# A change to a kernel

A Trainium2 kernel in raw Bass. Each change is traced through the code before it is run; then its result is given, and at the end why.

## The inputs

From the reference program:

~~~python
kernel_name = 'mk_macaron_d2_jaxref_r8_5c6e75'
~~~

The reference program's inputs, by name, type and shape:

~~~text
L0_attn_x: float32 [8, 512, 128]
L0_attn_A: float32 [32, 32]
L0_attn_Bm: float32 [32, 32]
L0_attn_C: float32 [128, 32]
L0_attn_D: float32 [128]
L0_attn_W_in: float32 [32, 128]
L0_attn_b_in: float32 [32]
L0_ffn_gate_w: float32 [8, 128]
L0_ffn_w1: float32 [8, 128, 512]
L0_ffn_b1: float32 [8, 512]
L0_ffn_w2: float32 [8, 512, 128]
L0_ffn_b2: float32 [8, 128]
L1_attn_w_qkv: float32 [128, 384]
L1_attn_w_out: float32 [128, 128]
L1_ffn_ln_gamma: float32 [128]
L1_ffn_ln_beta: float32 [128]
L1_ffn_mu: float32 [128, 16, 16]
L1_ffn_scale: float32 [1]
L1_ffn_w1: float32 [16, 128, 32]
L1_ffn_b1: float32 [16, 32]
L1_ffn_w2: float32 [16, 32, 128]
L1_ffn_b2: float32 [16, 128]
~~~

## The kernel

This version passes the check below. Parts that the changes do not touch are left out, as marked.

~~~python
from contextlib import ExitStack
import concourse.bass as bass
import numpy as np
from concourse import mybir
F32 = mybir.dt.float32
BF16 = mybir.dt.bfloat16
I32 = mybir.dt.int32
ALU = mybir.AluOpType
ACT = mybir.ActivationFunctionType
AX = mybir.AxisListType
P = 128
B, S, D = 8, 512, 128
T = B * S // P
TB = S // P
N = 32
NJ = P // N
LEVELS = 9
E, F = 8, 512
FC = F // P
ROWS = T + E - 1
# ... lines 21 to 25 left out
STACK = DH * len(Q_PART)
# ... lines 27 to 34 left out
C_ALL = C_ONE + 256
R_COS, R_SIN, R_MQ, R_MK, R_ALL = 0, S, 2 * S, 2 * S + P, 2 * S + 2 * P
def shape_constants():
# ... lines 38 to 40 left out
    c[:, C_EM:C_EM + E * T] = np.repeat(np.arange(E) - E, T)
# ... lines 42 to 65 left out
class Chain:
    def __init__(self, engine, sem, n=0):
        self.engine, self.sem, self.n = engine, sem, n
    def mark(self, instruction):
        instruction.then_inc(self.sem, 1)
        self.n += 1
    def sync(self):
        self.engine.wait_ge(self.sem, self.n)
    def __call__(self, instruction):
        self.mark(instruction)
        self.sync()
def build(nc, a, consts, rotary, out, xhat_dram, yrow_dram, stages="fsf"):
    ctx = ExitStack()
    with ctx:
        def sb(name, shape, dt=F32):
            return ctx.enter_context(nc.sbuf_tensor(name, shape, dt))
        def sem(name):
            return ctx.enter_context(nc.semaphore(name))
        psum = ctx.enter_context(nc.psum_tensor("psum", [P, 8 * 512], F32))
        bank = [psum[:, 512 * i:512 * i + 512] for i in range(8)]
        psum_pair = [psum[:, 1024 * i + 1024:1024 * i + 2048] for i in range(2)]
        x = sb("x", [P, T, D])
        cst = sb("cst", [P, C_ALL])
        ident = cst[:, C_ID:C_ID + P]
# ... lines 90 to 95 left out
        xh = sb("xh", [P, 8, D])
# ... lines 97 to 108 left out
        w1 = arena2[:, 0:4096].rearrange("p (e f) -> p e f", e=E)
        w2 = arena2[:, 4096:8192].rearrange("p (e c d) -> p e c d", e=E, c=FC)
        b1rows = arena2[:, 8192:10240].bitcast(BF16)
        b2rows = arena2[:, 10240:10752].bitcast(BF16)
# ... lines 113 to 115 left out
        gateT = sb("gateT", [P, E])
        gate_rows = arena4[0:E, 6400:6400 + D]
        r_log = carve(arena4, 0, (E, T))
        r_exp = carve(arena4, 256, (E, T))
        r_eq = carve(arena4, 512, (E, T))
        r_one = carve(arena4, 768, (E, T))
        r_onebf = carve(arena4, 5840, (E, T), BF16)
        r_tot = carve(arena4, 1024, (E, T))
        r_scan = carve(arena4, 1280, (E, T))
        r_t = carve(arena4, 1536, (8, T))
        r_e = sb("r_e", [P, 8, E])
        r_ti = sb("r_ti", [P, 3, T], I32)
        r_ei = sb("r_ei", [P, 2, E], I32)
        expert_cmp = carve(arena4, 5248, (ROWS, E))[0:1]
# ... lines 130 to 137 left out
        xg = carve(arena4, 1792, (AHEAD, D))
# ... lines 139 to 141 left out
        yg = carve(arena4, 4864, (3, D))
        yback = arena[:, 0:T * D].rearrange("p (t d) -> p t d", t=T)
        win_rows = arena3[0:N, 9600:9728]
        win_z = carve(arena3, 8448, (NJ, P))
        bm_rows = carve(arena3, 9472, (NJ, N))[0:N]
        bm_diag = arena3[:, 9216:9344]
        c_rows = carve(arena3, 9344, (NJ, N))
        c_diag = carve(arena3, 7936, (NJ, D))
        b_in = sb("b_in", [P, 1])
        d_rep = arena3[:, 9728:9856]
        a_pow = carve(arena3, 6144, (LEVELS, 64 + P))
        a_powT = carve(arena3, 8960, (2, P))
# ... lines 154 to 157 left out
        gamma = sb("gamma", [P, D])
        beta = sb("beta", [P, D])
        mscale = sb("mscale", [P, 1])
        mw1 = sb("mw1", [P, ME, MH])
        mw2 = sb("mw2", [P, MG, D])
        mb1 = sb("mb1", [P, MG])
        mb2 = sb("mb2", [P, 2, D])
        xn = carve(arena3, 0, (T, D))
        square = carve(arena4, 0, (8, D))
# ... lines 167 to 170 left out
        slot_in = carve(arena2, 10240, (2, D))
# ... lines 172 to 185 left out
        wqkv = sb("wqkv", [P, 3 * D])
        wqk = sb("wqk", [P, 4, P])
        wout = sb("wout", [P, D])
        q_stack = [carve(arena, 4096 * i, (H, S), BF16) for i in range(2)]
        k_stack = [carve(arena2, 4096 * i, (H, S), BF16) for i in range(2)]
        prob_e = [carve(arena3, TB * E_LEN * i, (TB, E_LEN)) for i in range(2)]
        v_aug = [carve(arena4, 2048 * i, (TB, H, 32)) for i in range(2)]
        o_t = [carve(arena4, 4096 + 2048 * i, (TB, S)) for i in range(2)]
        raw = sb("raw", [P, 2, S])
        rope = carve(arena2, 8192, (2, S))
        cut = sb("cut", [P, 2, 3, S], BF16)
        neg_m = sb("neg_m", [P, 2, TB, H])
        m_left = sb("m_left", [P, TB, DH])
        m_cut = sb("m_cut", [P, 2, TB, 3, H // 2], BF16)
        m_rows = carve(arena2, 10240, (2, S), BF16)[0:3 * H // 2]
        o_den = sb("o_den", [P, H])
        o_tok = carve(arena2, 9216, (TB, D))
        o_hd = arena2[:, 9728:9728 + S]
        attw_in, att_w = sem("attw_in"), sem("att_w")
        mixw_in, mix_set = sem("mixw_in"), [sem(f"mix_set{i}") for i in range(4)]
        x_in = [sem(f"x_in{i}") for i in range(4)]
        cst_in, w1_in, w2_in, bias_in, biasrow_in = (sem(n) for n in (
            "cst_in", "w1_in", "w2_in", "bias_in", "biasrow_in"))
# ... lines 209 to 215 stand in the diff
            if "a" in stages:
                sp.dma_start(rot[:], rotary).then_inc(attw_in, 16)
                sp.dma_start(wqkv[:], a["L1_attn_w_qkv"]).then_inc(attw_in, 16)
                sp.dma_start(wout[:], a["L1_attn_w_out"]).then_inc(attw_in, 16)
            if "m" in stages:
                sp.dma_start(mu[:], a["L1_ffn_mu"].rearrange("d e s -> d (e s)")).then_inc(mixw_in, 16)
                sp.dma_start(gamma[:], a["L1_ffn_ln_gamma"].partition_broadcast(P)).then_inc(mixw_in, 16)
                sp.dma_start(beta[:], a["L1_ffn_ln_beta"].partition_broadcast(P)).then_inc(mixw_in, 16)
                sp.dma_start(mscale[:], a["L1_ffn_scale"].partition_broadcast(P)).then_inc(mixw_in, 16)
                sp.dma_start(mw1[:], a["L1_ffn_w1"].rearrange("e d h -> d e h")).then_inc(mixw_in, 16)
                for q in range(MG):
                    sp.dma_start(mw2[MH * q:MH * q + MH], a["L1_ffn_w2"].rearrange("(g q) h d -> q h g d", q=MG)[q]).then_inc(mixw_in, 16)
                    sp.dma_start(mb1[MH * q:MH * q + MH], a["L1_ffn_b1"].rearrange("(g q) h -> q h g", q=MG)[q],
                                 allow_slow_non_contiguous=True).then_inc(mixw_in, 16)
                for e in range(ME):
                    h, r = e // 8, MS * (e % 8)
# ... lines 232 to 238 stand in the diff
                mix_loads(sp)
                return
            sp.dma_start(bsplit[:, 0, 0, :], a["L0_ffn_b1"].rearrange("e f -> (e f)").rearrange("(p i) -> p i", p=P)).then_inc(bias_in, 16)
            sp.dma_start(bsplit[:, 1, 0, 0:8], a["L0_ffn_b2"].rearrange("e f -> (e f)").rearrange("(p i) -> p i", p=P)).then_inc(bias_in, 16)
            mix_loads(sp)
            sp.dma_start(w1[:], a["L0_ffn_w1"].rearrange("e d f -> d e f")).then_inc(w1_in, 16)
            sp.wait_ge(bias_cut, 1)
            sp.wait_ge(rows_zeroed, 2)
            for r in range(3):
# ... lines 248 to 253 stand in the diff
                for j in range(NJ):
                    act.dma_start(bm_rows[:, j, :], a["L0_attn_Bm"]).then_inc(scanw_in, 16)
                    act.dma_start(c_rows[:, j, :], a["L0_attn_C"]).then_inc(scanw_in, 16)
                    act.dma_start(b_in[N * j:N * j + N, :], a["L0_attn_b_in"].rearrange("(n o) -> n o", o=1)).then_inc(scanw_in, 16)
                act.dma_start(d_rep[:], a["L0_attn_D"].partition_broadcast(P)).then_inc(scanw_in, 16)
                act.wait_ge(zeroed, 1)
                for j in range(NJ):
                    act.dma_start(a_pow[N * j:N * j + N, 0, 64 + N * j:64 + N * j + N], a["L0_attn_A"]).then_inc(a_in, 16)
            if "f" in stages:
                act.dma_start(w2[:], a["L0_ffn_w2"].rearrange("e (c f) d -> f e c d", f=P)).then_inc(w2_in, 16)
        def setup_gpsimd(pool):
            if "f" in stages:
                pool.memset(b1rows[:], 0.0).then_inc(rows_zeroed, 1)
                pool.memset(b2rows[:], 0.0).then_inc(rows_zeroed, 1)
            pool.memset(a_pow[:], 0.0).then_inc(zeroed, 1)
            pool.memset(win_z[:], 0.0)
            pool.memset(bm_diag[:], 0.0)
            pool.memset(c_diag[:], 0.0).then_inc(zeroed, 1)
        def setup_vector(dve, chain):
            dve.wait_ge(cst_in, 16)
            nc.vector.tensor_copy(tri[:], cst[:, C_TRI:C_TRI + P])
            nc.vector.tensor_copy(iota_bf[:], cst[:, C_IOTA:C_IOTA + P])
            nc.vector.memset(ones_bf[:], 1.0)
            chain(nc.vector.memset(ones3[:], 0.0))
            nc.vector.memset(ones3[0:3, :], 1.0).then_inc(bf_ready, 1)
            if "f" in stages:
                dve.wait_ge(bias_in, 32)
            for w, n in ((0, 32), (1, 8)) if "f" in stages else ():
                v, left = bsplit[:, w, 0, 0:n], bsplit[:, w, 1, 0:n]
                part = [bparts[:, w, r, 0:n] for r in range(3)]
                chain(nc.vector.tensor_copy(part[0], v))
                chain(nc.vector.tensor_tensor(left, v, part[0], ALU.subtract))
                chain(nc.vector.tensor_copy(part[1], left))
                chain(nc.vector.tensor_tensor(part[2], left, part[1], ALU.subtract))
            dve.sem_inc(bias_cut, 1)
# ... lines 289 to 327 stand in the diff
        stats_chain = Chain(None, sem("stats_v"))
        taken = set()
        def stats_take(dve, n, g):
            if n == len(stages) or ("take", n, g) in taken:
                return
            taken.add(("take", n, g))
            stats_chain.engine = dve
            if n == 0:
                dve.wait_ge(x_in[g], 16)
            else:
                dve.wait_ge(x_done[n], GT * g + GT)
            for t in range(GT * g, GT * g + GT):
                nc.vector.bn_stats(half_stats[:, t, :], x[:, t, :]).then_inc(stat_sem, 1)
            dve.wait_ge(stat_sem, T * n + GT * g + GT)
            c = slice(GT * g, GT * g + GT)
            me, m2e, mo, m2o = (half_stats[:, c, k] for k in (1, 2, 4, 5))
            nc.vector.tensor_tensor(st[:, 2, c], me, mo, ALU.add)
            nc.vector.tensor_tensor(st[:, 3, c], me, mo, ALU.subtract)
            stats_chain(nc.vector.tensor_tensor(st[:, 4, c], m2e, m2o, ALU.add))
            nc.vector.tensor_scalar(mean[:, c], st[:, 2, c], 0.5, None, ALU.mult)
            stats_chain(nc.vector.scalar_tensor_tensor(st[:, 5, c], st[:, 3, c], float(P // 4), st[:, 3, c], ALU.mult, ALU.mult))
            stats_chain(nc.vector.tensor_tensor(st[:, 6, c], st[:, 4, c], st[:, 5, c], ALU.add))
            scale, shift = ((1.0 + EPS) / P, EPS * EPS) if stages[n] == "m" else (1.0 / P, EPS)
            nc.vector.tensor_scalar(st[:, 7, c], st[:, 6, c], scale, shift, ALU.mult, ALU.add).then_inc(var_sem, 1)
        def stats_root(act, n, g):
            if n == len(stages) or ("root", n, g) in taken:
                return
            taken.add(("root", n, g))
            c = slice(GT * g, GT * g + GT)
            act.wait_ge(var_sem, GROUPS * n + g + 1)
            nc.scalar.activation(st[:, 8, c], st[:, 7, c], ACT.Sqrt).then_inc(root_sem, 1)
        def stats_finish(dve, n, g):
            if n == len(stages) or ("finish", n, g) in taken:
                return
            taken.add(("finish", n, g))
            c = slice(GT * g, GT * g + GT)
# ... lines 364 to 372 left out
        def normalise_scalar(act, n, s, at, copy_to, stored=None, stored_at=None):
            def tiles(g):
                act.wait_ge(ready_sem, GROUPS * n + g + 1)
                for r in range(GT):
# ... lines 377 to 380 left out
                    t = slice(GT * g + r, GT * g + r + 1)
                    nc.scalar.activation(xh[:, r, :], x[:, GT * g + r, :], ACT.Identity, bias=shift_by[:, t],
                                         scale=rstd[:, t]).then_inc(s["normed"], 1)
                for h in range(2):
                    act.wait_ge(s["turned"], at["turned"] + GT * g + TB * h + TB)
                    nc.scalar.copy(xT[:, h, :], bank[h][:]).then_inc(s["xT_ready"], 1)
            stats_root(act, n, 0)
            for g in range(1, GROUPS):
                stats_root(act, n, g)
                tiles(g - 1)
            tiles(GROUPS - 1)
        FFN_COUNTS = dict(v=0, normed=T, turned=T, xT_ready=B, gated=B, log_ready=1, exp_ready=1,
                          one_ready=1, ranked=1, hot_ready=1, inverted=1, rows_ready=1, expert_ready=1, g_turned=ROWS,
                          xgT=ROWS, h_mm=ROWS, h_relu=ROWS, h_turned=ROWS, hT_ready=ROWS, y_mm=ROWS, y_ready=ROWS)
        RING_COUNTS = dict(stored=[16 * 4] * 2, gathered=[16 * len(range(i, ROWS, AHEAD)) for i in range(AHEAD)],
                           scattered=[16 * len(range(i, ROWS, 3)) for i in range(3)], back=[16] * 4)
        ffn_sems = {k: sem(f"f_{k}") for k in FFN_COUNTS}
        ffn_rings = {k: [sem(f"f_{k}{i}") for i in range(len(v))] for k, v in RING_COUNTS.items()}
        chains = {"f": 0, "m": 0}
        def ffn(n):
            s, at = ffn_sems, {k: v * stages[:n].count("f") for k, v in FFN_COUNTS.items()}
            stored, gathered, scattered, back = (ffn_rings[k] for k in RING_COUNTS)
            for k, counts in RING_COUNTS.items():
                at[k] = [v * stages[:n].count("f") for v in counts]
            def sync(sp):
                rows = xhat_dram.rearrange("(t p) d -> p t d", p=P)
                with sp.Fori(0, 4) as i:
                    for h in range(2):
                        sp.wait_ge(s["normed"], at["normed"] + 8 * i + 4 * h + 4)
                        sp.dma_start(rows[:, bass.ds(8 * i + 4 * h, 4), :], xh[:, 4 * h:4 * h + 4, :]).then_inc(stored[h], 16)
                for q in range(3):
                    sp.wait_ge(scattered[q], at["scattered"][q] + 16 * (ROWS // 3))
                for q in range(4):
                    sp.dma_start(yback[:, 8 * q:8 * q + 8, :],
                                 yrow_dram.rearrange("(t p) d -> p t d", p=P)[:, 8 * q:8 * q + 8, :]).then_inc(back[q], 16)
            def vector(dve):
                chain = Chain(dve, s["v"], chains["f"])
                dve.wait_ge(s["gated"], at["gated"] + B)
                chain(nc.vector.tensor_copy(r_log[:], bank[2][:, 0:T * E].rearrange("p (t e) -> p e t", e=E)))
                by_token = lambda v: v.rearrange("p e t -> p t e")
                over_e = lambda v: v.unsqueeze(1).to_broadcast([P, E, T])
                over_t = lambda v: v.unsqueeze(2).to_broadcast([P, E, T])
                top, esum, prob, first, dest, lane, row = (r_t[:, k, :] for k in range(7))
                em = cst[:, C_EM:C_EM + E * T].rearrange("p (e t) -> p e t", e=E)
                chain(nc.vector.tensor_reduce(top, by_token(r_log[:]), AX.X, ALU.max))
                nc.vector.tensor_tensor(r_exp[:], r_log[:], over_e(top), ALU.subtract).then_inc(s["log_ready"], 1)
                chain(nc.vector.tensor_tensor(r_eq[:], r_log[:], over_e(top), ALU.is_equal))
                chain(nc.vector.tensor_tensor(r_scan[:], r_eq[:], em, ALU.mult))
                chain(nc.vector.tensor_reduce(first, by_token(r_scan[:]), AX.X, ALU.min))
                chain(nc.vector.tensor_tensor(r_one[:], em, over_e(first), ALU.is_equal))
                nc.vector.tensor_copy(r_onebf[:], r_one[:]).then_inc(s["one_ready"], 1)
                dve.wait_ge(s["exp_ready"], at["exp_ready"] + 1)
                chain(nc.vector.tensor_reduce(esum, by_token(r_log[:]), AX.X, ALU.add))
                chain(nc.vector.reciprocal(prob, esum))
                chain(nc.vector.tensor_scalar(prob, prob, 0.5, None, ALU.mult))
                dve.wait_ge(s["ranked"], at["ranked"] + 1)
                chain(nc.vector.tensor_copy(r_tot[:], bank[3][:, 256:512].rearrange("p (e t) -> p e t", e=E)))
                flat = lambda v: v.rearrange("p e t -> p (e t)")
                one = cst[:, C_ONE:C_ONE + 256]
# ... lines 440 to 445 left out
                nc.vector.tensor_tensor_scan(tiles_to, one[:, 0:E], tiles, 0.0, ALU.mult, ALU.add)
                chain(nc.vector.tensor_tensor_scan(cnt_to, one[:, 0:E], cnt, 0.0, ALU.mult, ALU.add))
# ... lines 448 to 464 left out
                ramp = cst[:, C_TILE:C_TILE + ROWS].unsqueeze(1).to_broadcast([P, T, ROWS])
                tcol = cst[:, C_TCOL:C_TCOL + T].unsqueeze(2).to_broadcast([P, T, ROWS])
                chain(nc.vector.tensor_tensor(tile_hot[:, 2], ramp, row.unsqueeze(2).to_broadcast([P, T, ROWS]), ALU.is_equal))
                nc.vector.tensor_tensor(tile_hot[:, 0], tile_hot[:, 2], tcol, ALU.mult)
                nc.vector.tensor_scalar(tile_hot[:, 1], tile_hot[:, 2], cst[:, C_P1:C_P1 + 1], None, ALU.mult).then_inc(s["hot_ready"], 1)
                ends = r_e[0:1, 2, :].unsqueeze(1).to_broadcast([1, ROWS, E])
                tile_no = cst[0:1, C_TILE:C_TILE + ROWS].unsqueeze(2).to_broadcast([1, ROWS, E])
                chain(nc.vector.tensor_tensor(expert_cmp[:], ends, tile_no, ALU.is_le))
                chain(nc.vector.tensor_reduce(expert_f[:], expert_cmp[:], AX.X, ALU.add))
                nc.vector.tensor_scalar(expert_of[:], expert_f[:], float(E - 1), None, ALU.min).then_inc(s["expert_ready"], 1)
# ... lines 475 to 485 left out
                def result(j, k, used):
                    dve.wait_ge(s["y_mm"], at["y_mm"] + j + 1)
                    if later(used):
                        dve.wait_ge(scattered[k % 3], at["scattered"][k % 3] + used)
                    nc.vector.tensor_copy(yg[:, k % 3, :], bank[6 + k % 2][:, 0:D]).then_inc(s["y_ready"], 1)
                def six(i):
                    for k in range(6):
                        hidden(6 * i + k + 1, k + 1)
                        result(6 * i + k, k, 16 * (2 * i + k // 3))
                hidden(0, 0)
                peeled(dve, 0, 6, six)
                for j in range(36, ROWS):
                    if j + 1 < ROWS:
                        hidden(j + 1, j + 1)
                    result(j, j, 16 * (j // 3))
                for g in range(GROUPS):
                    dve.wait_ge(back[g], at["back"][g] + 16)
                    for t in range(GT * g, GT * g + GT):
                        nc.vector.scalar_tensor_tensor(x[:, t, :], yback[:, t, :], prob[:, t:t + 1], x[:, t, :],
                                                       ALU.mult, ALU.add).then_inc(x_done[n + 1], 1)
                    stats_after(dve, n + 1, g)
            def scalar(act):
# ... lines 508 to 513 stand in the diff
                def relu(j, k):
                    act.wait_ge(s["h_mm"], at["h_mm"] + j + 1)
                    nc.scalar.activation(hid[:, k % 2, :], bank[2 + k % 2][:], ACT.Relu).then_inc(s["h_relu"], 1)
                tokens(0, 0)
                with act.Fori(0, 6) as i:
                    for k in range(6):
                        tokens(6 * i + k + 1, k + 1)
                        relu(6 * i + k, k)
                for j in range(36, ROWS):
                    if j + 1 < ROWS:
                        tokens(j + 1, j + 1)
                    relu(j, j)
            def tensor(pe):
                if n == stages.index("f"):
                    pe.wait_ge(placed_w, 1)
                with pe.Fori(0, 4) as i:
                    for h in range(2):
                        for k in range(TB):
                            pe.wait_ge(s["normed"], at["normed"] + 8 * i + 4 * h + k + 1)
                            pe.transpose(bank[h][:, k * P:k * P + P], xh[:, 4 * h + k, :], ident).then_inc(s["turned"], 1)
                    for h in range(2):
                        pe.wait_ge(s["xT_ready"], at["xT_ready"] + 2 * i + h + 1)
                        for k in range(TB):
                            last = pe.matmul(bank[2][:, bass.ds((8 * i + 4 * h + k) * E, E)], xT[:, h, k * P:k * P + P],
                                             gateT[:], start=True, stop=True)
                        last.then_inc(s["gated"], 1)
                pe.wait_ge(bf_ready, 1)
                pe.wait_ge(s["one_ready"], at["one_ready"] + 1)
# ... lines 542 to 547 stand in the diff
                last.then_inc(s["inverted"], 1)
                pe.wait_ge(s["rows_ready"], at["rows_ready"] + 1)
                pe.wait_ge(s["expert_ready"], at["expert_ready"] + 1)
                pe.wait_ge(w1_in, 16)
                pe.wait_ge(w2_in, 16)
                pe.wait_ge(biasrow_in, 16 * 6)
                def turn_in(j, k, have):
                    pe.wait_ge(gathered[k % AHEAD], at["gathered"][k % AHEAD] + have)
                    pe.transpose(bank[k % 2][:, 0:P], xg[:, k % AHEAD, :], ident).then_inc(s["g_turned"], 1)
                def up(j, k):
                    e = pe.value_load(expert_of[0:1, bass.ds(j, 1)], min_val=0, max_val=E - 1)
                    pe.wait_ge(s["xgT"], at["xgT"] + j + 1)
                    pe.matmul(bank[2 + k % 2][:], ones3[:], b1rows[:, bass.ds(e * F, F)], start=True, stop=False)
                    pe.matmul(bank[2 + k % 2][:], xgT[:, k % 2, :], w1[:, bass.ds(e, 1), :], start=False, stop=True).then_inc(s["h_mm"], 1)
                def turn_hidden(j, k):
                    pe.wait_ge(s["h_relu"], at["h_relu"] + j + 1)
                    for c in range(FC):
                        last = pe.transpose(bank[4 + k % 2][:, c * P:c * P + P], hid[:, k % 2, c * P:c * P + P], ident)
                    last.then_inc(s["h_turned"], 1)
                def down(j, k):
                    e = pe.value_load(expert_of[0:1, bass.ds(j, 1)], min_val=0, max_val=E - 1)
                    pe.wait_ge(s["hT_ready"], at["hT_ready"] + j + 1)
                    if later(j):
                        pe.wait_ge(s["y_ready"], at["y_ready"] + j)
                    pe.matmul(bank[6 + k % 2][:, 0:D], ones3[:], b2rows[:, bass.ds(e * D, D)], start=True, stop=False)
                    for c in range(FC):
                        last = pe.matmul(bank[6 + k % 2][:, 0:D], hidT[:, k % 2, c, :], w2[:, bass.ds(e, 1), c, :],
# ... lines 575 to 612 left out
        def scan(n):
            s = {k: sem(f"s{n}_{k}") for k in (
                "v normed turned xT_ready u_mm u_kept ub_mm level_mm level_done d_added y_mm").split()}
            at = dict.fromkeys(s, 0)
            def vector(dve):
                chain = Chain(dve, s["v"])
# ... lines 619 to 621 left out
                for l in range(LEVELS):
# ... lines 623 to 635 left out
            def gpsimd(pool):
                pool.wait_ge(scanw_in, 16 * (2 + 3 * NJ))
                with pool.Fori(0, B) as b:
                    pool.wait_ge(s["normed"], TB * b + TB)
                    tiles = x[:, bass.ds(TB * b, TB), :]
                    pool.tensor_tensor(tiles, tiles, d_rep[:].unsqueeze(1).to_broadcast([P, TB, D]), ALU.add).then_inc(s["d_added"], 1)
            def scalar(act):
                normalise_scalar(act, n, s, at, xT)
                act.wait_ge(scanw_in, 16 * (2 + 3 * NJ))
# ... lines 645 to 647 left out
            def tensor(pe):
                for g in range(2):
                    with pe.Fori(0, 2) as i:
                        for h in range(2):
                            for k in range(TB):
                                pe.wait_ge(s["normed"], 16 * g + 8 * i + 4 * h + k + 1)
                                pe.transpose(bank[h][:, k * P:k * P + P], xh[:, 4 * h + k, :], ident).then_inc(s["turned"], 1)
                        for h in range(2):
                            pe.wait_ge(s["xT_ready"], 4 * g + 2 * i + h + 1)
                            for k in range(TB):
                                last = pe.matmul(bank[2 + g][:, bass.ds((2 * i + h) * P, P)], win_z[:, k, :],
                                                 xT[:, h, k * P:k * P + P], start=(k == 0), stop=(k == TB - 1))
                            last.then_inc(s["u_mm"], 1)
                for g in range(2):
                    pe.wait_ge(s["u_kept"], g + 1)
                    pe.matmul(bank[4 + g][:], bm_diag[:], half(u1, g), start=True, stop=True).then_inc(s["ub_mm"], 1)
                for l in range(LEVELS):
                    step = 1 << l
                    for g in range(2):
# ... lines 667 to 669 left out
                        if step < P:
                            pe.matmul(to[:, :, step:], a_pow[:, l, 64:], h[:, :, 0:P - step], start=True, stop=True)
                            last = pe.matmul(to[:, :, 0:step], a_pow[:, l, 32:160], h[:, :, P - step:], start=True, stop=True)
                        else:
                            shift = N * step // P
                            last = pe.matmul(to, a_pow[:, l, 64 - shift:192 - shift], h, start=True, stop=True)
                        last.then_inc(s["level_mm"], 1)
                for b in range(B):
                    if b == 0:
                        pe.wait_ge(s["level_done"], 2 * LEVELS + 1)
                    if b == 3:
                        pe.wait_ge(s["level_done"], 2 * LEVELS + 2)
                    if b >= 4:
                        pe.wait_ge(x_done[n + 1], TB * (b - 3))
                    pe.matmul(bank[4 + b % 4][:], state[:, b, :], c_diag[:].rearrange("p j d -> p (j d)"), start=True, stop=True).then_inc(s["y_mm"], 1)
# ... lines 685 to 690 left out
        mix_sems = {k: sem(f"m_{k}") for k in MIX_COUNTS}
# ... lines 692 to 699 left out
        def mix(n):
            s, at = mix_sems, {k: v * stages[:n].count("m") for k, v in MIX_COUNTS.items()}
            def vector(dve):
                chain = Chain(dve, s["v"], chains["m"])
                if n == stages.index("m"):
# ... lines 705 to 708 left out
                def unit_of(g):
                    c = slice(GT * g, GT * g + GT)
# ... lines 711 to 742 left out
                def keep_in(b):
                    dve.wait_ge(s["in_mm"], at["in_mm"] + b + 1)
                    dve.wait_ge(s["weights"], at["weights"] + b + 1)
                    for j in range(2):
                        nc.vector.tensor_scalar(slot_in[:, j, :], bank[1][:, j * D:j * D + D], inv_d[:, bass.ds(b, 1), j:j + 1], None,
# ... lines 748 to 766 left out
                for h in range(2):
                    for j in range(2):
                        dve.wait_ge(s["out_mm"], at["out_mm"] + 2 * h + j + 1)
                        nc.vector.tensor_tensor(slot_out[:, h, 4 * j:4 * j + 4, :], bank[2 + 2 * h + j][:].rearrange("p (b d) -> p b d", b=4),
                                                mb2[:, h, :].unsqueeze(1).to_broadcast([P, 4, D]), ALU.add).then_inc(s["out_kept"], 1)
                for b in range(B):
                    dve.wait_ge(s["y_mm"], at["y_mm"] + b + 1)
                    for k in range(TB):
                        t = TB * b + k
                        nc.vector.scalar_tensor_tensor(x[:, t, :], bank[Y_BANK[b % 4]][:, k * D:k * D + D], inv_c[:, t:t + 1], x[:, t, :],
# ... lines 777 to 780 left out
            def gpsimd(pool):
                def units(b):
# ... lines 783 to 785 left out
                    tiles = slice(TB * b, TB * b + TB)
                    if b >= 2:
                        pool.wait_ge(s["turned"], at["turned"] + TB * (b - 1))
                    pool.tensor_tensor(xh[:, TB * h:TB * h + TB, :], xn[:, tiles, :], st[:, 4, tiles].unsqueeze(2).to_broadcast([P, TB, D]),
# ... lines 790 to 793 left out
            def scalar(act):
                def squares(g):
# ... lines 796 to 800 left out
                    c = slice(GT * g, GT * g + GT)
                    nc.scalar.activation(st[:, 2, c], st[:, 5, c], ACT.Sqrt).then_inc(s["norm_sqrt"], 1)
                def copy_xT(b, h):
                    act.wait_ge(s["turned"], at["turned"] + TB * b + TB)
                    nc.scalar.copy(xT[:, h, :], bank[0][:]).then_inc(s["xT_ready"], 1)
# ... lines 806 to 816 left out
                def keep_c(b):
                    act.wait_ge(s["turn_c0"], at["turn_c0"] + b + 1)
                    nc.scalar.copy(combT[:, 0, bass.ds(b, 1), :], bank[6][:]).then_inc(s["kept_c0"], 1)
                def keep_d(b, h):
                    act.wait_ge(s["turn_d0"], at["turn_d0"] + b + 1)
                    nc.scalar.copy(disp[:, h, 0:2, :].rearrange("p k s -> p (k s)"), bank[6][:]).then_inc(s["kept_d0"], 1)
                def keep_slots(b):
                    act.wait_ge(s["in_turned"], at["in_turned"] + b + 1)
                    nc.scalar.copy(slotT[:, :, bass.ds(b, 1), :], bank[1][:, SLOTS:].rearrange("p (e s) -> p e s", e=ME)).then_inc(s["slotT"], 1)
# ... lines 826 to 835 left out
                if n == stages.index("m"):
# ... lines 837 to 852 left out
                for g in range(MG):
                    act.wait_ge(s["h_mm"], at["h_mm"] + g + 1)
                    for q in range(MG):
                        r = slice(MH * q, MH * q + MH)
                        nc.scalar.activation(hid_diag[r, g, :, q, :], bank[g % 2][r, 0:P].rearrange("p (b s) -> p b s", b=B), ACT.Gelu,
                                             bias=mb1[r, g:g + 1]).then_inc(s["h_gelu"], 1)
            def tensor(pe):
                if n == stages.index("m"):
                    pe.wait_ge(mix_set[0], 1)
                    pe.matmul(bank[0][:, 0:SLOTS], cst[:, C_ONE:C_ONE + P], mu_t[:, 0], start=True, stop=True).then_inc(mix_set[1], 1)
                    pe.wait_ge(mix_set[3], 1)
                def turn_tokens(b, h):
# ... lines 865 to 867 left out
                    for k in range(TB):
                        pe.transpose(bank[0][:, k * P:k * P + P], xh[:, TB * h + k, :], ident).then_inc(s["turned"], 1)
# ... lines 870 to 883 left out
                def turn_c(b, h):
                    pe.wait_ge(s["exp_c"], at["exp_c"] + TB * b + TB)
                    for j in range(2):
                        if later(b):
                            pe.wait_ge(s[f"kept_d{j}"], at[f"kept_d{j}"] + b)
                        for k in range(TB):
                            last = pe.transpose(bank[6 + j][:, k * P:k * P + P], comb[:, h, k, j * P:j * P + P], ident)
                        last.then_inc(s[f"turn_c{j}"], 1)
                def turn_d(b, h):
                    pe.wait_ge(s["exp_d"], at["exp_d"] + 2 * b + 2)
                    for m in range(2):
                        pe.wait_ge(s[f"kept_c{m}"], at[f"kept_c{m}"] + b + 1)
                        for k in range(2):
                            for j in range(2):
                                c = SLOTS * k + P * j
                                last = pe.transpose(bank[6 + m][:, c:c + P], disp_s[:, h, j, (2 * m + k) * P:(2 * m + k + 1) * P], ident)
                        last.then_inc(s[f"turn_d{m}"], 1)
                def slots_in(b, h):
                    for m in range(2):
                        pe.wait_ge(s[f"kept_d{m}"], at[f"kept_d{m}"] + b + 1)
                    for j in range(2):
                        for k in range(TB):
                            last = pe.matmul(bank[1][:, j * D:j * D + D], disp[:, h, k, j * P:j * P + P], xn[:, bass.ds(TB * b + k, 1), :],
                                             start=(k == 0), stop=(k == TB - 1))
                    last.then_inc(s["in_mm"], 1)
                def turn_slots(b):
# ... lines 910 to 912 left out
                    for j in range(2):
                        last = pe.transpose(bank[1][:, SLOTS + j * P:SLOTS + j * P + P], slot_in[:, j, :], ident)
# ... lines 915 to 947 left out
                for h in range(2):
                    pe.wait_ge(s["h_gelu"], at["h_gelu"] + MG * (2 * h + 2))
                    for j in range(2):
                        for b in range(4 * j, 4 * j + 4):
                            for g in (2 * h, 2 * h + 1):
                                r = 64 * (g % 2)
                                last = pe.matmul(bank[2 + 2 * h + j][r:r + 64, (b % 4) * D:(b % 4) * D + D],
# ... lines 955 to 957 left out
                for b in range(B):
                    if b >= 4:
                        pe.wait_ge(x_done[n + 1], TB * (b - 3))
                    for k in range(TB):
                        for j in range(2):
                            last = pe.matmul(bank[Y_BANK[b % 4]][:, k * D:k * D + D], combT[:, j, b, k * P:k * P + P], slot_out[:, j, b, :],
# ... lines 964 to 966 left out
        def attention(n):
            s = {k: sem(f"a{n}_{k}") for k in (
                "v normed misc_mm misc_read rope_v parts max_mm max_read exp_mm "
                "prob values sums_mm sums_read m_cut m_rows den set_up rope_read tick".split())}
            stack_in = [sem(f"a{n}_stack_in{i}") for i in range(2)]
            m_in = [sem(f"a{n}_m_in{i}") for i in range(2)]
# ... lines 973 to 1022 left out
            def tensor(pe):
                pe.wait_ge(att_w, 1)
                def step_(i, par, step, m):
# ... lines 1026 to 1029 left out
                    if step == "xt":
                        for k in range(TB):
                            pe.wait_ge(s["normed"], TB * (i + 1) + k + 1)
                            last = pe.transpose(to[:, k * P:k * P + P], xh[:, 4 * nxt + k, :], ident)
                    elif step[0] == "p":
                        last = pe.matmul(to[:], wqk[:, int(step[1]), :], xT[:, nxt, :], start=True, stop=True)
                    elif step == "v":
                        for k in range(TB):
                            last = pe.matmul(to[:, k * P:k * P + P], xT[:, par, k * P:k * P + P], wqkv[:, 2 * D:], start=True, stop=True)
# ... lines 1039 to 1044 left out
                    elif step[0] == "n":
                        pe.wait_ge(s["sums_read"], TB * (i - 1))
                        k = int(step[1])
                        for g in range(TB):
                            last = pe.transpose(to[:, g * P:g * P + P], o_t[par][:, g, k * P:k * P + P], ident)
                    elif step == "to":
                        for k in range(TB):
                            last = pe.transpose(to[:, k * P:k * P + P], o_tok[:, k, :], ident)
# ... lines 1053 to 1070 left out
                def exponents(i, par, hh, which):
                    prev = 1 - par
                    rows = STACK + 3
                    if hh % HALF == 0:
                        pe.wait_ge(m_in[hh // HALF], 16 * i)
                    for kind, h, u in UNITS[hh][which:which + 1]:
# ... lines 1077 to 1080 left out
                        for head, k, to in (((h, 0, bank[b0][:]), (h, 1, bank[b0 + 1][:, 0:3 * P]), (h, 3, bank[b0 + 1][:, 3 * P:])) if kind == "a"
                                            else ((h - 1, 2, bank[b0][:, 0:2 * P]), (h, 2, bank[b0][:, 2 * P:]))):
                            pe.matmul(to, k_stack[prev][0:rows, head, k * P:k * P + P], q_stack[prev][0:rows, head, k * P:], start=True, stop=False)
# ... lines 1084 to 1109 left out
            def vector(dve):
                chain = Chain(dve, s["v"])
                if n == stages.index("a"):
                    dve.wait_ge(attw_in, 48)
                    nc.vector.tensor_copy(ident_bf[:], ident)
                    nc.vector.tensor_copy(mask_q[:], rot[:, R_MQ:R_MQ + P])
                    nc.vector.tensor_copy(mask_k[:], rot[:, R_MK:R_MK + P])
                    for m in range(2):
                        w = wqkv[:, m * D:m * D + D].rearrange("p (a h d) -> p a d h", a=2, d=DH)
                        to = [wqk[:, 2 * m + r, :].rearrange("p (a d h) -> p a d h", a=2, d=DH) for r in range(2)]
                        lo, hi = slice(0, DH // 2), slice(DH // 2, DH)
# ... lines 1121 to 1125 left out
                def body(i, par):
                    for hh in range(H):
                        if maxing(i):
# ... lines 1129 to 1135 left out
                            if hh % HALF == HALF - 1:
# ... lines 1137 to 1148 left out
                                dve.sem_inc(s["m_cut"], 1)
                        for step, m in odd_jobs(i, hh):
                            if step[0] == "m":
# ... lines 1152 to 1158 left out
                                dve.sem_inc(s["misc_read"], 1)
# ... lines 1160 to 1168 left out
                            elif step == "wo":
# ... lines 1170 to 1173 left out
                                dve.sem_inc(s["misc_read"], 1)
# ... lines 1175 to 1203 left out
            def scalar(act):
# ... lines 1205 to 1207 left out
                def body(i, par):
# ... lines 1209 to 1212 left out
                    for hh in range(H):
# ... lines 1214 to 1235 left out
                        for b, g, number in groups(i, hh):
                            vpar = par if g == 3 else 1 - par
                            act.wait_ge(s["sums_mm"], number + 1)
                            nc.scalar.copy(o_t[vpar][:, g, :], bank[6][:]).then_inc(s["sums_read"], 1)
                        for step, m in odd_jobs(i, hh):
                            if step == "xt":
                                act.wait_ge(s["misc_mm"], m + 1)
                                nc.scalar.copy(xT[:, nxt, :], bank[7][:]).then_inc(s["misc_read"], 1)
                            elif step[0] == "p":
# ... lines 1245 to 1248 left out
                                nc.scalar.copy(raw[:, r % 2, :], bank[7][:]).then_inc(s["misc_read"], 1)
                            elif step == "v":
                                act.wait_ge(s["misc_mm"], m + 1)
                                act.wait_ge(s["set_up"], 6)
                                nc.scalar.copy(v_aug[par][:, :, :, 0:DH], bank[7][:].rearrange("p (k h d) -> p k h d", k=TB, h=H)).then_inc(s["values"], 1)
                                act.wait_ge(s["values"], i + 1)
                                act.sem_inc(s["misc_read"], 1)
                            elif step == "to":
                                act.wait_ge(s["misc_mm"], m + 1)
                                nc.scalar.copy(o_hd[:], bank[7][:]).then_inc(s["misc_read"], 1)
                turns(act, body)
            def gpsimd(pool):
                if n and stages[n - 1] == "m":
                    pool.wait_ge(mix_sems["h_mm"], MG * stages[:n].count("m"))
                elif n:
                    pool.wait_ge(x_done[n], T)
                pool.wait_ge(zeroed, 2)
                setup = Chain(pool, s["set_up"])
# ... lines 1267 to 1277 left out
            def rotate(pool, issue, b):
                for m in range(2):
# ... lines 1280 to 1287 left out
                    pool.sem_inc(s["rope_read"], 1)
# ... lines 1289 to 1293 left out
                    pool.sem_inc(s["tick"], 1)
# ... lines 1295 to 1298 left out
                    pool.sem_inc(s["tick"], 1)
# ... lines 1300 to 1303 left out
                pool.sem_inc(s["parts"], 1)
# ... lines 1305 to 1323 left out
                    if active(i, "xt"):
                        for half in range(2):
                            stack(i + 1, 1 - par, half)
                turns(sp, body)
            return dict(sync=sync, vector=vector, scalar=scalar, tensor=tensor, gpsimd=gpsimd)
        kinds = {"f": ffn, "s": scan, "m": mix, "a": attention}
        parts = [kinds[k](n) for n, k in enumerate(stages)]
        block = ctx.enter_context(nc.Block())
        @block.sync
        def _(sp):
            load_sync(sp)
            for part in parts:
                part["sync"](sp)
            to = out.rearrange("b (k p) d -> p (b k) d", p=P)
            for g in range(GROUPS):
                sp.wait_ge(x_done[len(stages)], GT * g + GT)
                sp.dma_start(to[:, GT * g:GT * g + GT, :], x[:, GT * g:GT * g + GT, :]).then_inc(stored_out, 16)
            sp.wait_ge(stored_out, 16 * GROUPS)
        @block.scalar
        def _(act):
            load_scalar(act)
            for part in parts:
# ... lines 1346 to 1354 stand in the diff
        def _(pool):
            setup_gpsimd(pool)
            for part in parts:
                part["gpsimd"](pool)
        @block.tensor
        def _(pe):
            setup_tensor(pe)
            for part in parts:
                part["tensor"](pe)
STAGES = "fsfmam"
def kernel(**inputs):
    import concourse.bacc as bacc
    from concourse.bass_utils import run_bass_kernel_spmd
    nc = bacc.Bacc("TRN2", target_bir_lowering=False, num_devices=1)
    arrays = {f"in_{k}": np.ascontiguousarray(v) for k, v in inputs.items()}
    arrays["in_consts"] = shape_constants()
    arrays["in_rotary"] = rotary_constants()
    ap = {k: nc.dram_tensor(k, v.shape, F32, kind="ExternalInput").ap() for k, v in arrays.items()}
    out = nc.dram_tensor("out", (B, S, D), F32, kind="ExternalOutput").ap()
    xhat_dram = nc.dram_tensor("xhat_rows", (B * S, D), F32).ap()
    yrow_dram = nc.dram_tensor("result_rows", (B * S, D), F32).ap()
    build(nc, {k[3:]: v for k, v in ap.items()}, ap["in_consts"], ap["in_rotary"], out, xhat_dram, yrow_dram, STAGES)
    return run_bass_kernel_spmd(nc, [arrays], core_ids=[0]).results[0]["out"]
~~~

## The check

Each version is built for the chip and then run in the instruction-level simulator with its race detector on. The run must end, and the outputs must be finite and agree with the reference within bounds. A version can fail by a data race, a semaphore race, a deadlock, NaN or inf, wrong values, a read of memory that it has not written, or a refusal by the build. The simulator fills memory that was never written with NaN and refuses most reads of bytes that still belong to an earlier tile. The race detector takes semaphore waits and drains, with what follows from them, as order. Queue order serves between TensorE's matmuls and transposes, except in the row-tile case below; on another engine it does not order a compute instruction's write after an earlier compute instruction's read, whatever the distance. It also counts as data races, when nothing orders them, two engines on one PSUM bank and 32-partition quadrant, reads included; two matmuls from different row tiles of one tiling mode into one bank and quadrant; and two Pool instructions in which different Q7 cores both read or both write the same 16 partitions, the cores being counted from each operand's start partition. A wait on an engine's compute instruction covers its earlier compute instructions. Most reads of SBUF or PSUM bytes last written under another tensor's name are refused, padding included.

## Change 1, to the kernel above

~~~diff
--- before.py
+++ after.py
@@ -209,7 +209,7 @@
         gate_in, scanw_in, a_in = sem("gate_in"), sem("scanw_in"), sem("a_in")
         bf_ready, zeroed, bias_cut, turned_w, placed_w = (sem(n) for n in (
             "bf_ready", "zeroed", "bias_cut", "turned_w", "placed_w"))
-        pow_mm, pow_kept = sem("pow_mm"), sem("pow_kept")
+        pow_mm, pow_kept, scan_kept = sem("pow_mm"), sem("pow_kept"), sem("scan_kept")
         stored_out, rows_zeroed = sem("stored_out"), sem("rows_zeroed")
         x_done = [sem(f"x_done{i}") for i in range(len(stages) + 1)]
         def mix_loads(sp):
@@ -232,7 +232,6 @@
                     sp.dma_start(mb2[r:r + MS, h, :], a["L1_ffn_b2"][e].partition_broadcast(MS)).then_inc(mixw_in, 16)
         def load_sync(sp):
             xin = a["L0_attn_x"].rearrange("b (k p) d -> p (b k) d", p=P)
-            sp.dma_start(cst[:], consts).then_inc(cst_in, 16)
             for i in range(4):
                 sp.dma_start(x[:, 8 * i:8 * i + 8, :], xin[:, 8 * i:8 * i + 8, :]).then_inc(x_in[i], 16)
             if "f" not in stages:
@@ -248,6 +247,7 @@
                 sp.dma_start(b1rows[r:r + 1, :], bparts[:, 0, r, :]).then_inc(biasrow_in, 16)
                 sp.dma_start(b2rows[r:r + 1, :], bparts[:, 1, r, 0:8]).then_inc(biasrow_in, 16)
         def load_scalar(act):
+            act.dma_start(cst[:], consts).then_inc(cst_in, 16)
             act.dma_start(gate_rows[:], a["L0_ffn_gate_w"]).then_inc(gate_in, 16)
             if "s" in stages:
                 act.dma_start(win_rows[:], a["L0_attn_W_in"]).then_inc(scanw_in, 16)
@@ -289,39 +289,41 @@
             dve.wait_ge(turned_w, 1)
             chain(nc.vector.tensor_copy(gateT[:], bank[0][:, 0:E]))
             dve.sem_inc(placed_w, 1)
-            if "s" in stages:
-                dve.wait_ge(zeroed, 2)
-                dve.wait_ge(turned_w, 2)
-                for j in range(NJ):
-                    rows, cols = slice(N * j, N * j + N), slice(N * j, N * j + N)
-                    chain(nc.vector.tensor_copy(win_z[:, j, cols], bank[1][:, 0:N]))
-                    chain(nc.vector.tensor_copy(bm_diag[rows, cols], bank[1][rows, 128:128 + N]))
-                    chain(nc.vector.tensor_copy(c_diag[rows, j, :], bank[1][rows, 256:256 + D]))
-                chain(nc.vector.tensor_copy(a_powT[:, 0, :], bank[1][:, 384:512]))
-                dve.sem_inc(placed_w, 1)
-                for l in range(1, LEVELS):
-                    dve.wait_ge(pow_mm, l)
-                    chain(nc.vector.tensor_copy(a_pow[:, l, 64:], bank[2 + l % 2][:, 0:P]))
-                    chain(nc.vector.tensor_copy(a_powT[:, l % 2, :], bank[2 + l % 2][:, P:2 * P]))
-                    dve.sem_inc(pow_kept, 1)
+        def scan_setup_scalar(act):
+            keep = Chain(act, scan_kept)
+            act.wait_ge(zeroed, 2)
+            act.wait_ge(turned_w, 2)
+            for j in range(NJ):
+                rows = cols = slice(N * j, N * j + N)
+                keep.mark(nc.scalar.copy(win_z[:, j, cols], bank[4][:, 0:N]))
+                keep.mark(nc.scalar.copy(bm_diag[rows, cols], bank[4][rows, 128:128 + N]))
+                keep.mark(nc.scalar.copy(c_diag[rows, j, :], bank[4][rows, 256:256 + D]))
+            keep(nc.scalar.copy(a_powT[:, 0, :], bank[4][:, 384:512]))
+            act.sem_inc(placed_w, 1)
+            for l in range(1, LEVELS):
+                act.wait_ge(pow_mm, l)
+                keep.mark(nc.scalar.copy(a_pow[:, l, 64:], bank[5 + l % 2][:, 0:P]))
+                keep(nc.scalar.copy(a_powT[:, l % 2, :], bank[5 + l % 2][:, P:2 * P]))
+                act.sem_inc(pow_kept, 1)
         def setup_tensor(pe):
             pe.wait_ge(cst_in, 16)
             pe.wait_ge(gate_in, 16)
             pe.transpose(bank[0][:, 0:E], gate_rows[:], ident[0:E, 0:E]).then_inc(turned_w, 1)
-            if "s" in stages:
-                pe.wait_ge(scanw_in, 16 * (2 + 3 * NJ))
-                pe.wait_ge(a_in, 16 * NJ)
-                pe.transpose(bank[1][:, 0:N], win_rows[:], ident[0:N, 0:N])
-                pe.transpose(bank[1][:, 128:128 + N], bm_rows[:].rearrange("m j n -> m (j n)"), ident[0:N, 0:N])
-                pe.transpose(bank[1][:, 256:256 + D], c_rows[:].rearrange("m j n -> m (j n)"), ident)
-                pe.transpose(bank[1][:, 384:512], a_pow[:, 0, 64:], ident).then_inc(turned_w, 1)
-                pe.wait_ge(placed_w, 2)
-                for l in range(1, LEVELS):
-                    if l > 1:
-                        pe.wait_ge(pow_kept, l - 1)
-                    last, lastT = a_pow[:, l - 1, 64:], a_powT[:, (l - 1) % 2, :]
-                    pe.matmul(bank[2 + l % 2][:, 0:P], lastT, last, start=True, stop=True)
-                    pe.matmul(bank[2 + l % 2][:, P:2 * P], last, lastT, start=True, stop=True).then_inc(pow_mm, 1)
+        def scan_setup_tensor(pe):
+            pe.wait_ge(scanw_in, 16 * (2 + 3 * NJ))
+            pe.wait_ge(a_in, 16 * NJ)
+            pe.transpose(bank[4][:, 0:N], win_rows[:], ident[0:N, 0:N])
+            pe.transpose(bank[4][:, 128:128 + N], bm_rows[:].rearrange("m j n -> m (j n)"), ident[0:N, 0:N])
+            pe.transpose(bank[4][:, 256:256 + D], c_rows[:].rearrange("m j n -> m (j n)"), ident)
+            pe.transpose(bank[4][:, 384:512], a_pow[:, 0, 64:], ident).then_inc(turned_w, 1)
+            pe.wait_ge(placed_w, 2)
+            for l in range(1, LEVELS):
+                if l > 1:
+                    pe.wait_ge(pow_kept, l - 1)
+                last, lastT = a_pow[:, l - 1, 64:], a_powT[:, (l - 1) % 2, :]
+                pe.matmul(bank[5 + l % 2][:, 0:P], lastT, last, start=True, stop=True)
+                pe.matmul(bank[5 + l % 2][:, P:2 * P], last, lastT, start=True, stop=True).then_inc(pow_mm, 1)
+            pe.wait_ge(pow_kept, LEVELS - 1)
         GT = 8
         GROUPS = T // GT
         stat_sem, var_sem, root_sem, ready_sem = sem("stat"), sem("var"), sem("root"), sem("ready")
@@ -508,6 +510,8 @@
                 normalise_scalar(act, n, s, at, xT, stored, at["stored"])
                 act.wait_ge(s["one_ready"], at["one_ready"] + 1)
                 nc.scalar.activation(r_log[:], r_exp[:], ACT.Exp).then_inc(s["exp_ready"], 1)
+                if n == 0 and "s" in stages:
+                    scan_setup_scalar(act)
                 def tokens(j, k):
                     act.wait_ge(s["g_turned"], at["g_turned"] + j + 1)
                     nc.scalar.copy(xgT[:, k % 2, :], bank[k % 2][:, 0:P]).then_inc(s["xgT"], 1)
@@ -542,6 +546,8 @@
                 one_hot = r_onebf[:].rearrange("p e t -> p (e t)")
                 pe.matmul(bank[3][:, 0:256], tri[:], one_hot, start=True, stop=True)
                 pe.matmul(bank[3][:, 256:512], ones_bf[:], one_hot, start=True, stop=True).then_inc(s["ranked"], 1)
+                if n == 0 and "s" in stages:
+                    scan_setup_tensor(pe)
                 pe.wait_ge(s["hot_ready"], at["hot_ready"] + 1)
                 for t in range(T):
                     last = pe.matmul(bank[2][:, 0:2 * ROWS], lane_hot[:, t, :], tile_hot[:, 0:2, t, :], start=(t == 0), stop=(t == T - 1))
@@ -1346,9 +1352,9 @@
                 part["scalar"](act)
         @block.vector
         def _(dve):
-            setup_vector(dve, Chain(dve, sem("setup_v")))
             for g in range(GROUPS):
                 stats_after(dve, 0, g)
+            setup_vector(dve, Chain(dve, sem("setup_v")))
             for part in parts:
                 part["vector"](dve)
         @block.gpsimd
~~~

### Trace

1. The diff in its order.
- Semaphores: `scan_kept` is new.
- `load_sync`/`load_scalar`: the `cst` load moves from the SP queue to the ACT queue, still incrementing `cst_in` by 16.
- `setup_vector`: the scan block leaves DVE. It touched `win_z`, `bm_diag`, `c_diag`, `a_powT`, `a_pow`, `placed_w` and `pow_kept`.
- `scan_setup_scalar`: the same copies on ACT, from banks 4, 5 and 6 instead of 1, 2 and 3.
- `scan_setup_tensor`: the same transposes and matmuls, into banks 4, 5 and 6, plus a closing wait on `pow_kept`.
- ffn `scalar`: for n == 0, `scan_setup_scalar` runs after the Exp.
- ffn `tensor`: for n == 0, `scan_setup_tensor` runs after `ranked`.
- DVE block: the four `stats_after(dve, 0, g)` calls now come before `setup_vector`.

2. `cst` on the ACT queue. Does any reader lose its wait? DVE has `dve.wait_ge(cst_in, 16)` and PE has `pe.wait_ge(cst_in, 16)`. The semaphore has one DMA on it, so 16 still means that load alone has landed. The moved stats read `x`, guarded by `dve.wait_ge(x_in[g], 16)`, and their printed lines read nothing of `cst`. Nothing is lost here.

3. Counts of `scan_kept`. With NJ = 4 the first loop marks 12, then `keep(...)` for `a_powT` makes 13 and waits for 13. Each of 8 levels adds 2, with a wait at 15, 17, ..., 29. ACT alone increments it. `act.sem_inc(placed_w, 1)` and each `pow_kept` increment follow such a wait, so the copies have completed when PE sees them.

4. `placed_w` now has two incrementers. Can ACT's increment meet the PE wait for 1? ACT first needs `turned_w` 2, which PE gives in `scan_setup_tensor`, after PE has passed `pe.wait_ge(placed_w, 1)`. The wait for 1 is therefore met only by DVE. `turned_w` is safe likewise: its second increment follows DVE's `gateT` work through `placed_w`.

5. Banks 4, 5 and 6. Transposes fill bank 4, and ACT reads after `turned_w` 2. Level 1 writes bank 6, level 2 bank 5, level 8 bank 5. Level l waits for `pow_kept` l - 1, so level 3 reuses bank 6 only after level 1 was read. `pe.wait_ge(pow_kept, LEVELS - 1)` = 8 precedes `turn_hidden` (banks 4 and 5) and `down` (bank 6). DVE meanwhile reads bank 3, which PE leaves alone. ACT may read PSUM and write SBUF, so the operands are legal.

6. Does later ffn data overwrite `win_rows`, `bm_rows`, `c_rows` or `a_powT` before the later setup? These lie in `arena3` at 8960 to 9728. The carves of `tile_hot`, `lane_hot`, `hid` and `hidT` are left out, so this cannot be settled from the printed lines.

7. Zeroing. `act.wait_ge(zeroed, 2)` covers the Pool memsets of `a_pow`, `win_z`, `bm_diag` and `c_diag`, the last of which carries the second increment. The scan stage's PE reads come after `pow_kept` 8 on the same queue.

8. The moved stats. What must be finished before `setup_vector` starts? ffn's DVE code opens with `dve.wait_ge(s["gated"], at["gated"] + B)`, that is 8. All eight gated increments need all 32 normalised tiles, and ACT's `tiles(g)` begins with `act.wait_ge(ready_sem, GROUPS * n + g + 1)`. `ready_sem` must therefore reach 4 before DVE passes that first ffn wait, and no printed DVE code between the stats loop and it finishes stats. `stats_finish(dve, ...)` is the DVE routine that follows `stats_root`. Its body and `stats_after` are left out, but all four groups have to be finished within the four `stats_after` calls.

9. What does finishing need from ACT? `rstd` comes after the Sqrt that `stats_root` writes to `st[:, 8, c]`, with `root_sem` incremented. ACT calls `stats_root` for n = 0 only inside `normalise_scalar`. `load_scalar` has none, and ffn's `scalar` opens with `normalise_scalar`. The order there is root 0, root 1, `tiles(0)`, root 2, `tiles(1)`, root 3, `tiles(2)`, `tiles(3)`.

10. Running ACT by hand. Root 0 needs `var_sem` 1 and root 1 needs `var_sem` 2; DVE gives both. `tiles(0)` needs `ready_sem` 1, which is attainable, and issues eight Identity activations, so `normed` = 8. It then meets `act.wait_ge(s["turned"], at["turned"] + GT * g + TB * h + TB)`, with g = 0, h = 0: `turned` >= 4. Root 2 sits behind that wait.

11. Who increments `turned`? PE does, in ffn `tensor`, after `if n == stages.index("f"): pe.wait_ge(placed_w, 1)`. With STAGES = "fsfmam" the index is 0, so the wait applies at n = 0. The first `placed_w` increment is `dve.sem_inc(placed_w, 1)` in `setup_vector`; ACT's comes later still, in `scan_setup_scalar`.

12. Running DVE by hand. Takes 0 to 3 need only `x_in` and DVE's own semaphores. Finishing groups 0 and 1 needs roots 0 and 1, which ACT supplies. Finishing group 2 needs root 2, held behind ACT's `turned` 4. That needs PE past `placed_w` 1, which needs `setup_vector`, which now lies behind the finish of groups 2 and 3. The cycle is DVE (root 2) → ACT (`turned` 4) → PE (`placed_w` 1) → DVE.

13. Could some line break the cycle? Pool and SP never increment `placed_w`, `turned` or `root_sem` in the printed lines, and the only printed Sqrt for n = 0 is in `stats_root`. Before the change `setup_vector` ran first: `placed_w` was raised without needing the statistics, so PE could turn `tiles(0)` while DVE waited for root 2. The cycle depends on no timing.

14. Ranking. The unresolved arena3 overlap and the whole scan setup come after `ranked`, which is never reached. The moved wait structure stops DVE, ACT and PE for good at group 2 of the first stage, on every schedule. The forecast is a deadlock.

Verdict before the run: it deadlocks (chance of passing: 4 in 100).

### Result

The version deadlocked.

~~~text
DeadlockException: Deadlock detected!
simulate(): machine quiescent with 20 timeline(s) still parked — deadlock:
  core 0 I-2443: parked on SemWait { wait: SyncWait { sync_type: semaphore, id: 138, ant_name: Some("root"), wait_mode: sem_ge_imm, wait_value: Some(3), wait_reg: None }, receive_overhead_ns: 7 }
  core 0 I-438: parked on SemWait { wait: SyncWait { sync_type: semaphore, id: 143, ant_name: Some("f_turned"), wait_mode: sem_ge_imm, wait_value: Some(4), wait_reg: None }, receive_overhead_ns: 8 }
[cut]
~~~

## Trying a fix

Step 12 of the trace found it. The message's `root` wait for 3 is DVE's, finishing group 2; `f_turned` for 4 is ACT's. The cut message does not show PE's `placed_w`. A repair must run `setup_vector` before anything needs the third root.

~~~diff
--- before.py
+++ after.py
@@ -1355,5 +1355,6 @@
             for g in range(GROUPS):
                 stats_after(dve, 0, g)
-            setup_vector(dve, Chain(dve, sem("setup_v")))
+                if g == 1:
+                    setup_vector(dve, Chain(dve, sem("setup_v")))
             for part in parts:
                 part["vector"](dve)
~~~

Groups 0 and 1 need at most `root` 2, which ACT gives before `tiles(0)`. `setup_vector` then raises `placed_w` and `bias_cut`, so PE can turn tiles and SP can reach its stores before DVE asks for the third root. No semaphore total changes. The risk is a fault hidden so far: left-out carves that overlap the scan's source rows in `arena3`, or statistics buffers that overlap setup data. The waits and banks printed for the moved scan setup look sound, so a pass is likely. Chance of passing: 83 in 100.

The patched version passed the check.

The run confirms that the order of waits now completes in the simulator; the patched version was not run on a chip. It cures the fault and keeps the moved scan setup, the `cst` load and the early `stats_after` calls for g = 0 and 1. Groups 2 and 3 again stand behind the setup's loads. "A repair must run `setup_vector`" is too strong: this cycle needs only the first `placed_w`, which ACT could raise after copying `gateT` in `load_scalar`. That alone need not be a whole repair with the setup after group 3: SP would still wait for `bias_cut` before its stores of `xh`, and whether ACT's later tiles wait for those stores stands in left-out lines of `normalise_scalar`. That `root` 3 is DVE's wait rests on left-out lines.

## Why change 1 failed

In-order instruction streams cannot leave a circle of semaphore waits, and the circle here is read from the code. Before the change `setup_vector` stood ahead of every DVE wait for a root, so `dve.sem_inc(placed_w, 1)` depended on none of them. It also raises `bias_cut`, for which SP waits before its stores of `xh`, so the old order kept those clear as well. A chip would hang too, since the Trainium skill's page on hangs lists unsatisfiable semaphore waits as a cause.

The trace in hindsight. The forecast was right. Step 12 decided it, with steps 9 to 11 supplying the links. Steps 8, 9 and 12 inferred from the left-out `stats_after` and `stats_finish` bodies that DVE finishes groups there; the parked `root` wait supports this, and so does the pass once the setup stands after group 1. Step 6's doubt about `arena3` stood on left-out carves. The deadlock came before that code, and the pass of the patched version, which keeps the late scan setup, answers it for the check.

To carry over. When a block that raises a semaphore is moved behind waits on the same engine, follow each of those waits through the other engines' in-order code and check that none needs the increment just delayed.
